# A change to a kernel

A Trainium2 kernel in Tile for eight cores. Each change is traced through the code before it is run; then its result is given, and at the end why.

## The inputs

From the reference program:

~~~python
kernel_name = 'mk_adaln_d1_jaxref_r8_597daf'
~~~

The reference program's inputs, by name, type and shape, before any split over the cores:

~~~text
L0_attn_x: bfloat16 [4, 512, 128]
L0_attn_emb_weight: bfloat16 [32, 16]
L0_attn_qkv_w: bfloat16 [3072, 128]
L0_attn_o_w: bfloat16 [128, 1024]
L0_ffn_router_w: bfloat16 [160, 128]
L0_ffn_expert_bias: bfloat16 [160]
L0_ffn_w_gate: bfloat16 [160, 64, 128]
L0_ffn_w_down: bfloat16 [160, 128, 64]
L0_ffn_w_gate_shared: bfloat16 [64, 128]
L0_ffn_w_down_shared: bfloat16 [128, 64]
L0_c: bfloat16 [4, 128]
L0_wmod: bfloat16 [128, 768]
~~~

## The kernel

This version passes the check below.

~~~python
import numpy as np
import ml_dtypes
from concourse import mybir
import concourse.bass as bass
BF = mybir.dt.bfloat16
F32 = mybir.dt.float32
I32 = mybir.dt.int32
AF = mybir.ActivationFunctionType
OP = mybir.AluOpType
AX = mybir.AxisListType
OKSUM = 128 * 32 + 16 * 512
LOWS = [0, 1, 2, 3, 4, 5, 6, 7, 8, 12, 16, 23, 32, 46, 64, 91]
def input_shard_spec():
    return {
        "L0_attn_x": (("core_a", "core_b"), None, None),
        "L0_c": (("core_a", "core_b"), None),
    }
def _bucket(rel):
    a = abs(rel)
    b = max(k for k in range(16) if LOWS[k] <= a)
    return b + (16 if rel > 0 else 0)
def _bias_select():
    d = np.zeros((2, 32, 512), np.float32)
    for half, s in ((0, 1), (1, -1)):
        far = 31 if s > 0 else 15
        for n in range(511):
            d[half, _bucket(s * (255 - n)), n] += 1.0
            d[half, far, n] -= 1.0
    return d
def kernel(tc, ins, outs):
    nc = tc.nc
    bf16 = ml_dtypes.bfloat16
    eye = np.eye(128, dtype=np.float32)
    c_sel = nc.inline_tensor(_bias_select().astype(bf16), name="c_sel")
    c_perm = nc.inline_tensor(np.stack([np.concatenate([eye[::-1], eye], 1), np.concatenate([eye, eye[::-1]], 1)]).astype(bf16), name="c_perm")
    c_eye = nc.inline_tensor(eye.astype(bf16), name="c_eye")
    c_selx = nc.inline_tensor(np.repeat(eye[0:32, 0:32], 64, axis=1).astype(bf16), name="c_selx")
    x = ins["L0_attn_x"]
    cv = ins["L0_c"]
    wmod = ins["L0_wmod"]
    qkv = ins["L0_attn_qkv_w"]
    o_w = ins["L0_attn_o_w"]
    emb = ins["L0_attn_emb_weight"]
    rw = ins["L0_ffn_router_w"]
    eb = ins["L0_ffn_expert_bias"]
    wg = ins["L0_ffn_w_gate"].rearrange("e i h -> (e i) h")
    wd = ins["L0_ffn_w_down"]
    wgs = ins["L0_ffn_w_gate_shared"]
    wds = ins["L0_ffn_w_down_shared"]
    b_dram = nc.dram_tensor("b_scr", [16, 512], F32)
    e_dram = nc.dram_tensor("e_scr", [16, 512], BF)
    c_dram = [nc.dram_tensor(f"c_scr{t}", [160, 128], BF) for t in range(2)]
    from contextlib import ExitStack
    ET = mybir.EngineType
    with ExitStack() as st:
        cst = st.enter_context(tc.sbuf_pool(name="cst", bufs=1))
        wrk = st.enter_context(tc.sbuf_pool(name="wrk", bufs=3))
        prg = st.enter_context(tc.sbuf_pool(name="prg", bufs=6))
        srg = st.enter_context(tc.sbuf_pool(name="srg", bufs=20))
        big = st.enter_context(tc.psum_pool(name="big", bufs=2))
        st.enter_context(tc.manual_schedule(engines={ET.PE, ET.Activation, ET.DVE, ET.Pool, ET.SP}))
        st_a = ExitStack()
        epl = st_a.enter_context(tc.sbuf_pool(name="epl", bufs=1))
        pp = st.enter_context(tc.psum_pool(name="pp", bufs=1))
        wup = cst.tile([128, 512], BF, name="wup")
        nc.vector.memset(wup[:], 0.0)
        pe_half = nc.tensor.snap(nc.tensor.partition_id() % 2)
        pe_t = [nc.tensor.snap(64 - 64 * pe_half), nc.tensor.snap(64 * pe_half)]
        xt = cst.tile([128, 4, 128], BF, name="xt")
        nc.sync.dma_start(out=xt[:], in_=x[0].rearrange("(a p) d -> p a d", p=128))
        cT = cst.tile([128, 1], BF, name="cT")
        nc.scalar.dma_start(out=cT[:], in_=cv.rearrange("o d -> d o"))
        nc.scalar.preload_act_table_set("natural_log_exp_and_others")
        sel = cst.tile([32, 2, 512], BF, name="sel")
        nc.gpsimd.dma_start(out=sel[:], in_=c_sel.rearrange("o p f -> p o f"))
        em = cst.tile([32, 16], BF, name="em")
        nc.gpsimd.dma_start(out=em[:], in_=emb[:, :])
        p_half = nc.gpsimd.snap(nc.gpsimd.partition_id() % 2)
        p_blk = [nc.gpsimd.snap(p_half * (3 - 2 * t) + t) for t in range(2)]
        perm = cst.tile([128, 256], BF, name="perm")
        nc.gpsimd.dma_start(out=perm[:], in_=c_perm[bass.ds(p_half, 1), :, :].rearrange("o p f -> p (o f)"))
        wm = cst.tile([128, 768], BF, name="wm")
        nc.sync.dma_start(out=wm[:], in_=wmod[:, :])
        wq = cst.tile([128, 3072], BF, name="wq")
        for j in range(3):
            nc.sync.dma_start_transpose(out=wq[:, 1024 * j:1024 * j + 1024].unsqueeze(1), in_=qkv[1024 * j:1024 * j + 1024, :])
        wgT = cst.tile([128, 10240], BF, name="wgT")
        wdT = cst.tile([128, 80, 128], BF, name="wdT")
        wdY = cst.tile([128, 80, 64], BF, name="wdY")
        owT = cst.tile([128, 8, 128], BF, name="owT")
        rwT = cst.tile([128, 160], BF, name="rwT")
        wgsT = cst.tile([128, 64], BF, name="wgsT")
        xres = cst.tile([128, 2, 128], BF, name="xres")
        def swap_a(eng, k0, k1):
            eng.tensor_copy(wdY[64:128, 8 * k0:8 * k1, :], wdT[0:64, 8 * k0:8 * k1, 64:128])
        def swap_b(eng, k):
            eng.tensor_copy(wdT[0:64, 8 * k:8 * k + 8, 64:128], wdT[64:128, 8 * k:8 * k + 8, 0:64])
            eng.tensor_copy(wdT[64:128, 8 * k:8 * k + 8, 0:64], wdY[64:128, 8 * k:8 * k + 8, :])
        def warm(pool, tag, n):
            wps = pool.tile([128, 512], F32, name="wps", tag=tag)
            for _ in range(n):
                nc.tensor.matmul(wps[:], lhsT=wup[:, 0:128], rhs=wup[:], start=True, stop=True)
        one_k = cst.tile([1, 128], BF, name="one_k")
        one_c = cst.tile([128, 1], F32, name="one_c")
        madd = cst.tile([128, 4], F32, name="madd")
        V = cst.tile([128, 4, 16, 65], BF, name="V")
        nc.vector.memset(one_k[:], 1.0)
        eps = cst.tile([128, 1], F32, name="eps")
        nc.vector.memset(eps[:], 1e-5)
        nhalf = cst.tile([128, 4], F32, name="nhalf")
        nc.vector.memset(nhalf[:], -0.5)
        nc.vector.memset(one_c[:], 1.0)
        nc.vector.memset(madd[:], 0.0)
        nc.vector.memset(madd[:, 1::2], 1.0)
        nc.vector.memset(V[:, :, :, 64:65], 1.0)
        cex = cst.tile([128, 1], F32, name="cex")
        crec = cst.tile([128, 1], F32, name="crec")
        sc32 = cst.tile([128, 1], F32, name="sc32")
        schl = cst.tile([128, 2], BF, name="schl")
        schl_b = cst.tile([128, 2, 128], BF, name="schl_b")
        modg = cst.tile([128, 2, 128], F32, name="modg")
        gsgn = cst.tile([128, 2, 128], F32, name="gsgn")
        gate = cst.tile([128, 2, 128], F32, name="gate")
        modc = cst.tile([128, 4], F32, name="modc")
        st1 = cst.tile([128, 4, 6], F32, name="st1")
        mv1 = cst.tile([128, 4, 2], F32, name="mv1")
        rs1 = cst.tile([128, 4], F32, name="rs1")
        xn = cst.tile([128, 4, 128], BF, name="xn")
        hT = cst.tile([128, 512], BF, name="hT")
        hTq = cst.tile([128, 256], BF, name="hTq")
        warm(big, "big", 3)
        e_ps = pp.tile([16, 512], F32, name="e_ps", tag="a")
        nc.tensor.matmul(e_ps[:], lhsT=em[:], rhs=sel[:, bass.ds(pe_half, 1), :].rearrange("p o f -> p (o f)"), start=True, stop=True)
        warm(big, "big", 1)
        e_sb = cst.tile([16, 512], BF, name="e_sb")
        nc.scalar.activation(cex[:], cT[:], AF.Exp, scale=-1.0)
        for a in range(4):
            nc.vector.bn_stats(st1[:, a, :], xt[:, a, :])
        for a in range(4):
            nc.vector.bn_aggr(mv1[:, a, :], st1[:, a, :])
        nc.vector.tensor_scalar(cex[:], cex[:], 1.0, None, OP.add)
        nc.vector.reciprocal(crec[:], cex[:])
        nc.vector.tensor_mul(sc32[:], cT[:], crec[:])
        nc.vector.tensor_copy(schl[:, 0:1], sc32[:])
        nc.vector.tensor_sub(schl[:, 1:2], sc32[:], schl[:, 0:1])
        nc.scalar.activation(rs1[:], mv1[:, :, 1], AF.Ln, bias=eps[:])
        nc.scalar.activation(rs1[:], rs1[:], AF.Exp, scale=-0.5)
        nc.scalar.activation(e_sb[:], e_ps[:], AF.Exp)
        nc.gpsimd.dma_start(out=e_dram[:, :], in_=e_sb[:])
        nc.gpsimd.tensor_scalar(schl_b[:], schl[:].unsqueeze(2).to_broadcast([128, 2, 128]), 2.0, None, OP.mult)
        modc_ps = pp.tile([128, 4], F32, name="modc_ps", tag="k")
        for n, j in enumerate((0, 1, 3, 4)):
            for z in range(2):
                nc.tensor.matmul(modc_ps[:, n:n + 1], lhsT=wm[:, 128 * j:128 * j + 128], rhs=schl[:, z:z + 1], start=(z == 0), stop=(z == 1))
        warm(big, "big", 1)
        wps = big.tile([128, 512], F32, name="wps", tag="big")
        nc.tensor.matmul(wps[:, 0:256], lhsT=wup[:, 0:128], rhs=wup[:, 0:256], start=True, stop=True)
        nmr = cst.tile([128, 1], F32, name="nmr")
        nc.vector.tensor_scalar(nmr[:], mv1[:, 3, 0:1], rs1[:, 3:4], -1.0, OP.mult, OP.mult)
        for a in range(3):
            nc.vector.tensor_scalar(xn[:, a, :], xt[:, a, :], mv1[:, a, 0:1], rs1[:, a:a + 1], OP.subtract, OP.mult)
        nc.scalar.activation(xn[:, 3, :], xt[:, 3, :], AF.Identity, scale=rs1[:, 3:4], bias=nmr[:])
        nc.vector.tensor_add(modc[:], modc_ps[:], madd[:])
        hq_ps = pp.tile([128, 256], F32, name="hq_ps", tag="q")
        h_ps = [pp.tile([128, 256], F32, name=f"h_ps{z}", tag="va"[z]) for z in range(2)]
        for a in range(4):
            xa = xn[:, bass.ds(pe_half * (3 - 2 * a) + a, 1), :].rearrange("p o d -> p (o d)")
            if a < 2:
                nc.tensor.matmul(hq_ps[:, 128 * a:128 * a + 128], lhsT=xa, rhs=perm[:, 128:256], start=True, stop=True)
            nc.tensor.matmul(h_ps[a // 2][:, 128 * (a % 2):128 * (a % 2) + 128], lhsT=xa, rhs=perm[:, 0:128], start=True, stop=True)
        warm(big, "big", 1)
        nc.scalar.activation(hTq[:], hq_ps[:], AF.Identity, scale=modc[:, 1:2], bias=modc[:, 0:1])
        for z in range(2):
            nc.vector.tensor_scalar(hT[:, 256 * z:256 * z + 256], h_ps[z][:], modc[:, 1:2], modc[:, 0:1], OP.mult, OP.add)
        idn = cst.tile([128, 128], BF, name="idn")
        nc.sync.dma_start(out=idn[:], in_=c_eye[:, :])
        idn32 = cst.tile([128, 128], F32, name="idn32")
        ebias = cst.tile([1, 160], BF, name="ebias")
        nc.sync.dma_start(out=ebias[:], in_=eb[:].unsqueeze(0))
        wds_n = cst.tile([128, 64], BF, name="wds_n")
        nc.sync.dma_start(out=wds_n[:], in_=wds[:, :])
        selx = cst.tile([32, 32, 64], BF, name="selx")
        nc.sync.dma_start(out=selx[:].rearrange("p e i -> p (e i)"), in_=c_selx[:, :])
        E = epl.tile([128, 16, 384], BF, name="E")
        base = e_dram[:, :]
        for g in range(4):
            src = bass.AP(base.tensor, 4 * g * 512, [[1, 128], [512, 4], [1, 384]])
            nc.sync.dma_start(out=E[:, 4 * g:4 * g + 4, :], in_=src)
        nc.sync.dma_start_transpose(out=owT[:], in_=o_w[:, :])
        nc.sync.dma_start_transpose(out=rwT[:].unsqueeze(1), in_=rw[:, :])
        nc.sync.dma_start_transpose(out=wgsT[:].unsqueeze(1), in_=wgs[:, :])
        nc.sync.dma_start_transpose(out=wgT[:].unsqueeze(1), in_=wg[:, :])
        wd_flat = wd[:, :, :]
        for k in (0, 40):
            nc.sync.dma_start_transpose(
                out=wdT[:, k:k + 40, :].rearrange("p k d -> p (k d)").unsqueeze(1),
                in_=bass.AP(wd_flat.tensor, 16384 * k, [[128, 5120], [1, 128]]))
        QT = cst.tile([128, 8, 256], BF, name="QT")
        KT = cst.tile([128, 8, 512], BF, name="KT")
        aT = cst.tile([128, 8, 2, 128], BF, name="aT")
        rec = cst.tile([128, 8, 2, 2, 1], F32, name="rec")
        Pt, Av, As, Tp, Sp = {}, {}, {}, {}, {}
        ORD = [(1, 0, 2, 3), (2, 1, 0, 3)]
        def evac(eng, out, in_):
            if eng is nc.scalar:
                nc.scalar.activation(out, in_, AF.Copy)
            else:
                eng.tensor_copy(out, in_)
        def proj_q(p, eng=nc.vector):
            q_ps = pp.tile([128, 256], F32, name="q_ps", tag="v" if p == 1 else "q")
            nc.tensor.matmul(q_ps[:], lhsT=wq[:, 128 * p:128 * p + 128], rhs=hTq[:], start=True, stop=True)
            evac(eng, QT[:, p, :], q_ps[:])
        def proj_k(p):
            k_ps = pp.tile([128, 512], F32, name="k_ps", tag="k")
            nc.tensor.matmul(k_ps[:], lhsT=wq[:, 1024 + 128 * p:1024 + 128 * p + 128], rhs=hT[:], start=True, stop=True)
            nc.vector.tensor_copy(KT[:, p, :], k_ps[:])
        def proj_v(a, g, eng, tag="v"):
            v_ps = pp.tile([128, 8, 64], F32, name="v_ps", tag=tag)
            nc.tensor.matmul(v_ps[:], lhsT=hT[:, 128 * a:128 * a + 128], rhs=wq[:, 2048 + 512 * g:2048 + 512 * g + 512], start=True, stop=True)
            pend.append((eng, V[:, a, 8 * g:8 * g + 8, 0:64], v_ps[:]))
        pend = []
        def evac_v():
            while pend:
                evac(*pend.pop(0))
        def scores(i, slots=range(4)):
            t, p = divmod(i, 8)
            if i not in Sp:
                Sp[i] = big.tile([128, 2, 4, 128], F32, name="s_ps", tag="big")
                Pt[i] = prg.tile([128, 2, 4, 128], BF, name="P", tag="p2")
            for s_ in slots:
                ka = ORD[t][s_]
                for h in range(2):
                    nc.tensor.matmul(
                        Sp[i][:, h, s_, :],
                        lhsT=KT[64 * h:64 * h + 64, p, 128 * ka:128 * ka + 128],
                        rhs=QT[64 * h:64 * h + 64, p, 128 * t:128 * t + 128], start=True, stop=True)
        def expo(i, a=0, b=4):
            nc.scalar.activation(Pt[i][:, :, a:b, :], Sp[i][:, :, a:b, :], AF.Exp, scale=0.125)
        def emul(i):
            t, p = divmod(i, 8)
            P = Pt[i]
            Eb = E[:, 2 * p:2 * p + 2, :].rearrange("p h (s q) -> p h s q", q=128)
            if i < 5:
                nc.gpsimd.tensor_mul(P[:, :, 0:2, :], P[:, :, 0:2, :], Eb[:, :, 0:2, :])
            elif t == 0:
                nc.gpsimd.tensor_mul(P[:, :, 0, :], P[:, :, 0, :], Eb[:, :, 0, :])
            else:
                nc.gpsimd.tensor_mul(P[:, :, 0, :], P[:, :, 0, :], Eb[:, :, 0, :])
        def emul_v(i):
            t, p = divmod(i, 8)
            P = Pt[i]
            Eb = E[:, 2 * p:2 * p + 2, :].rearrange("p h (s q) -> p h s q", q=128)
            b = 3 if t else 2
            nc.vector.tensor_mul(P[:, :, 1:b, :], P[:, :, 1:b, :], Eb[:, :, 1:b, :])
        def av_mm(i):
            t, p = divmod(i, 8)
            P = Pt[i]
            avb = pp.tile([128, 512], F32, name="av", tag="v" if i >= 5 and i % 2 else "a")
            av = avb[:, 0:130].rearrange("p (h d) -> p h d", h=2)
            Av[i] = av
            if i >= 5:
                nc.tensor.matmul(avb[:, 256:384], lhsT=wup[:, 0:128], rhs=wup[:, 0:128], start=True, stop=True)
            for h in range(2):
                for n, s_ in enumerate((3, 2, 1, 0)):
                    nc.tensor.matmul(av[:, h, :], lhsT=P[:, h, s_, :], rhs=V[:, ORD[t][s_], 2 * p + h, :], start=(n == 0), stop=(n == 3))
        def norm(i):
            t, p = divmod(i, 8)
            av = Av[i]
            nc.vector.reciprocal(rec[:, p, t], av[:, :, 64:65])
            As[i] = wrk.tile([128, 2, 64], BF, name="a_sb")
            nc.vector.tensor_mul(As[i][:], av[:, :, 0:64], rec[:, p, t].to_broadcast([128, 2, 64]))
        def transp_mm(i, a_sb):
            t_ps = pp.tile([128, 128], F32, name="t_ps", tag="q")
            nc.tensor.matmul(t_ps[:], lhsT=a_sb[:].rearrange("p h d -> p (h d)"), rhs=perm[:, 128:256], start=True, stop=True)
            Tp[i] = t_ps
        def transp_evac(i, eng):
            t, p = divmod(i, 8)
            evac(eng, aT[:, p, t, :], Tp[i][:])
        rw32 = cst.tile([128, 160], F32, name="rw32")
        wdsT = cst.tile([64, 128], BF, name="wdsT")
        spread = cst.tile([128, 2, 192], BF, name="spread")
        cntE = cst.tile([16, 1], F32, name="cntE")
        ejk = cst.tile([16, 512], BF, name="ejk")
        lok = cst.tile([128, 32], F32, name="lok")
        cnt = cst.tile([128, 1], F32, name="cnt")
        okf = cst.tile([1, 1], I32, name="okf")
        att, xps, lgp, cbp, acc, Su, Ct = {}, {}, {}, {}, {}, {}, {}
        def gates():
            modg_ps = pp.tile([128, 2, 128], F32, name="modg_ps", tag="a")
            for n, j in enumerate((2, 5)):
                for z in range(2):
                    nc.tensor.matmul(modg_ps[:, n, :], lhsT=schl_b[:, z, :], rhs=wm[:, 128 * j:128 * j + 128], start=(z == 0), stop=(z == 1))
            nc.scalar.activation(modg[:], modg_ps[:], AF.Copy)
        def gate_ops(k, z):
            if z == 0:
                nc.gpsimd.tensor_scalar(gsgn[:, k, :], modg[:, k, :], 0.0, -0.5, OP.is_ge, OP.add)
            if z == 1:
                nc.gpsimd.tensor_mul(gate[:, k, :], modg[:, k, :], gsgn[:, k, :])
            if z == 2:
                nc.gpsimd.tensor_scalar(gate[:, k, :], gate[:, k, :], 0.25, 2.0, OP.max, OP.mult)
            if z == 3:
                nc.gpsimd.tensor_mul(gate[:, k, :], gate[:, k, :], gsgn[:, k, :])
        def aside(i):
            if i in (1, 2, 3):
                gate_ops(0, i - 1)
            if i == 7:
                gate_ops(0, 3)
            if i == 10:
                nc.gpsimd.tensor_copy(rw32[:], rwT[:])
            if i in (5, 6):
                t = i - 5
                nc.gpsimd.tensor_copy(xres[:, t, :], xt[:, bass.ds(p_blk[t], 1), :].rearrange("p o d -> p (o d)"))
            if i == 8:
                nc.gpsimd.tensor_copy(idn32[:], idn[:])
            if i == 9:
                nc.gpsimd.memset(spread[:], 0.0)
                nc.gpsimd.tensor_copy(spread[:, :, 64:128], idn[:].rearrange("p (m r) -> p r m", r=2))
            if i == 8:
                ds_ps = pp.tile([64, 128], BF, name="ds_ps", tag="k")
                nc.tensor.transpose(ds_ps[:], wds_n[:], idn[:])
                nc.vector.tensor_copy(wdsT[:], ds_ps[:])
        x1 = cst.tile([128, 2, 128], F32, name="x1")
        st2 = cst.tile([128, 2, 6], F32, name="st2")
        mv2 = cst.tile([128, 2, 2], F32, name="mv2")
        rs2 = cst.tile([128, 2], F32, name="rs2")
        xn2 = cst.tile([128, 2, 128], F32, name="xn2")
        hhi = cst.tile([128, 2, 128], BF, name="hhi")
        hfu = cst.tile([128, 2, 128], F32, name="hfu")
        prb = cst.tile([128, 2, 160], F32, name="prb")
        prz = cst.tile([128, 2, 160], F32, name="prz")
        msk = prz
        mx8 = cst.tile([128, 2, 8], F32, name="mx8")
        sm = cst.tile([128, 2], F32, name="sm")
        rsm = cst.tile([128, 2], F32, name="rsm")
        cmb = cst.tile([128, 2, 160], BF, name="cmb")
        cbT = cst.tile([128, 2, 128], BF, name="cbT")
        cb0 = cst.tile([32, 2, 128], BF, name="cb0")
        ssh = cst.tile([64, 2, 128], BF, name="ssh")
        xsh = cst.tile([128, 2, 128], F32, name="xsh")
        xhl = cst.tile([128, 2, 2, 128], BF, name="xhl")
        NS = 16
        PICKED = (0,)
        def ptile(shape, dt, name):
            return pp.tile(shape, dt, name=name, tag="k")
        def oproj(t, ps):
            if t not in att:
                att[t] = pp.tile([128, 128], F32, name=f"att{t}", tag="ka"[t])
            for p in ps:
                nc.tensor.matmul(att[t][:], lhsT=aT[:, p, t, :], rhs=owT[:, p, :], start=(p == 0), stop=(p == 7))
        def x1_stage(t):
            nc.vector.tensor_mul(x1[:, t, :], att[t][:], gate[:, 0, :])
            nc.vector.tensor_add(x1[:, t, :], x1[:, t, :], xres[:, t, :])
            nc.vector.bn_stats(st2[:, t, :], x1[:, t, :])
            nc.vector.bn_aggr(mv2[:, t, :], st2[:, t, :])
        def rstd(t, eng):
            r = rs2[:, t:t + 1]
            if eng is nc.scalar:
                nc.scalar.activation(r, mv2[:, t, 1:2], AF.Ln, bias=eps[:])
                nc.scalar.activation(r, r, AF.Exp, scale=-0.5)
            else:
                nc.gpsimd.tensor_scalar(r, mv2[:, t, 1:2], 1e-5, None, OP.add)
                nc.gpsimd.tensor_tensor(r, r, nhalf[:, 0:1], OP.pow)
        def xn_stage(t):
            nc.vector.tensor_scalar(xn2[:, t, :], x1[:, t, :], mv2[:, t, 0:1], rs2[:, t:t + 1], OP.subtract, OP.mult)
        def x2_mm(t):
            xps[t] = ptile([128, 128], F32, f"x2_ps{t}")
            nc.tensor.transpose(xps[t][:], xn2[:, t, :], idn32[:])
        def x2_evac(t):
            nc.vector.tensor_scalar(hfu[:, t, :], xps[t][:], modc[:, 3:4], modc[:, 2:3], OP.mult, OP.add)
            nc.vector.tensor_copy(hhi[:, t, :], hfu[:, t, :])
        def lg_mm(t):
            lgp[t] = ptile([128, 160], F32, f"lg_ps{t}")
            nc.tensor.matmul(lgp[t][:], lhsT=one_k[:], rhs=ebias[:], start=True, stop=False)
            nc.tensor.matmul(lgp[t][:], lhsT=hfu[:, t, :], rhs=rw32[:], start=False, stop=True)
        def lg_post(t):
            nc.vector.max(mx8[:, t, :], lgp[t][:])
            nc.vector.match_replace(prz[:, t, :], mx8[:, t, :], lgp[t][:], -3.0e38)
        def mask(t):
            nc.vector.tensor_scalar(msk[:, t, :], prz[:, t, :], -2.9e38, None, OP.is_le)
        def probs(t):
            nc.scalar.activation(prb[:, t, :], lgp[t][:], AF.Tanh, scale=0.5)
        def cmb_vec(t):
            nc.vector.scalar_tensor_tensor(cmb[:, t, :], prb[:, t, :], 1.0, msk[:, t, :], OP.add, OP.mult, accum_out=sm[:, t:t + 1])
        def cmb_mm(t):
            cbp[t] = ptile([128, 2, 128], BF, f"cb_ps{t}")
            nc.tensor.transpose(cbp[t][:, 0, :], cmb[:, t, 2 * NS:160], idn[:])
            nc.tensor.transpose(cbp[t][0:32, 1, :], cmb[:, t, 0:2 * NS], idn[:])
        def cb_evac(t, eng=nc.sync):
            nc.vector.tensor_copy(cb0[:, t, :], cbp[t][0:32, 1, :])
            eng.dma_start(out=bass.AP(c_dram[t][:, :].tensor, 128 * 128, [[128, 16], [2048, 2], [1, 128]]), in_=cb0[:, t, :])
            nc.vector.tensor_copy(cbT[:, t, :], cbp[t][:, 0, :])
            eng.dma_start(out=bass.AP(c_dram[t][:, :].tensor, 0, [[128, 64], [8192, 2], [1, 128]]), in_=cbT[:, t, :])
        def fetch(t, c, eng=nc.sync):
            C = crg.tile([128, 16, 128], BF, name="C", tag="c4")
            Ct[t, c] = C
            for par in range(2):
                off = par * 8192 + (c - 1) * 2048 if c else 16384 + par * 2048
                src = bass.AP(c_dram[t][:, :].tensor, off, [[0, 64], [128, 16], [1, 128]])
                (nc.sync if par else eng).dma_start(out=C[64 * par:64 * par + 64, :, :], in_=src)
        Ups = {}
        def silu(t, g):
            nc.scalar.activation(Su[t, g][:], Ups[t, g][:], AF.Silu)
        def up(t, g, act=True):
            Su[t, g] = srg.tile([128, 8, 128], BF, name="S", tag="s2")
            u_ps = big.tile([128, 8, 128], F32, name="u_ps", tag="big")
            Ups[t, g] = u_ps
            for j in range(8):
                p = 8 * g + j
                nc.tensor.matmul(u_ps[:, j, :], lhsT=wgT[:, 128 * p:128 * p + 128], rhs=hhi[:, t, :], start=True, stop=True)
            if act:
                silu(t, g)
        csp = {}
        def pick(t, g):
            for z in range(2):
                cs_ps = pp.tile([128, 4, 128], F32, name="cs_ps", tag="qv"[z])
                csp[t, g, z] = cs_ps
                for j in range(4):
                    p = 8 * g + 4 * z + j
                    nc.tensor.matmul(cs_ps[:, j, :], lhsT=selx[:, 2 * p:2 * p + 2, :], rhs=cb0[:, t, :], start=True, stop=True)
        def weigh(t, g, zs=range(2)):
            S = Su[t, g]
            if t == 0 and g in PICKED:
                if (t, g, 0) not in csp:
                    pick(t, g)
                for z in zs:
                    cs_ps = csp[t, g, z]
                    nc.vector.tensor_mul(S[:, 4 * z:4 * z + 4, :], S[:, 4 * z:4 * z + 4, :], cs_ps[:])
            else:
                o = 8 * (g % 2)
                nc.vector.tensor_mul(S[:], S[:], Ct[t, g // 2][:, o:o + 8, :])
        def down(t, g):
            if g == 0:
                acc[t] = pp.tile([128, 128], F32, name=f"acc{t}", tag="ak"[t])
            for j in range(8):
                p = 8 * g + j
                nc.tensor.matmul(acc[t][:], lhsT=Su[t, g][:, j, :], rhs=wdT[:, p, :], start=(p == 0), stop=(p == 79))
        sps = {}
        def shared_up():
            sh_ps = ptile([64, 2, 128], F32, "sh_ps")
            nc.tensor.matmul(sh_ps[:], lhsT=wgsT[:], rhs=hhi[:], start=True, stop=True)
            nc.scalar.activation(ssh[:], sh_ps[:], AF.Silu)
        def shared_down():
            sps[0] = ptile([128, 2, 128], F32, "os_ps")
            for t in range(2):
                nc.tensor.matmul(sps[0][:, t, :], lhsT=ssh[:, t, :], rhs=wdsT[:], start=True, stop=True)
        def shared_add():
            nc.vector.tensor_mul(xsh[:], sps[0][:], gate[:, 1:2, :].to_broadcast([128, 2, 128]))
            nc.gpsimd.tensor_add(xsh[:], xsh[:], x1[:])
            nc.gpsimd.tensor_copy(xhl[:, 0, :, :], xsh[:])
            nc.gpsimd.tensor_sub(xhl[:, 1, :, :], xsh[:], xhl[:, 0, :, :])
            nc.vector.tensor_scalar(rsm[:], sm[:], 2e-9, 0.4, OP.add, OP.mult)
            nc.vector.reciprocal(rsm[:], rsm[:])
        def finish(t):
            yv, av, gv = yn[:, t, :], acc[t][:], gate[:, 1, :]
            yv, gv = [w.rearrange("p (d r) -> p d r", r=2) for w in (yv, gv)]
            nc.vector.scalar_tensor_tensor(yv, av.rearrange("p (r d) -> p d r", r=2), rsm[:, t:t + 1], gv, OP.mult, OP.mult)
        zps = {}
        def place(par, src, start, stop):
            for t in range(2):
                nc.tensor.matmul(zps[par][:], lhsT=spread[:, par, bass.ds(pe_t[t], 128)], rhs=src[:, t, :], start=start and t == 0, stop=stop and t == 1)
        def residual():
            for par in range(2):
                zps[par] = pp.tile([128, 128], F32, name="z_ps", tag="qv"[par])
                place(par, xhl[:, 0, :, :], True, False)
                place(par, xhl[:, 1, :, :], False, False)
        def interleave(yout):
            for par in range(2):
                place(par, yn, False, True)
                evac((nc.vector, nc.scalar)[par], yout[:, par, :], zps[par][:])
        def range_check(k):
            if k == 0:
                nc.vector.tensor_scalar(ejk[:], e_sb[:], 1e-10, None, OP.is_ge)
                nc.vector.scalar_tensor_tensor(ejk[:], e_sb[:], 1e10, ejk[:], OP.is_le, OP.mult, accum_out=cntE[:])
                recf = rec[:].rearrange("p a b c o -> p (a b c o)")
                nc.vector.tensor_scalar(lok[:], recf, 1e-30, None, OP.is_ge)
                nc.vector.scalar_tensor_tensor(lok[:], recf, 1e20, lok[:], OP.is_le, OP.mult, accum_out=cnt[:])
            else:
                ok_ps = ptile([1, 1], F32, "ok_ps")
                nc.tensor.matmul(ok_ps[:], lhsT=cnt[:], rhs=one_c[:], start=True, stop=False)
                nc.tensor.matmul(ok_ps[:], lhsT=cntE[:], rhs=one_c[0:16, :], start=False, stop=True)
                nc.vector.tensor_copy(okf[:], ok_ps[:])
        proj_q(0, nc.scalar)
        for z in range(2):
            k_ps = pp.tile([128, 256], F32, name="k_ps", tag="ka"[z])
            nc.tensor.matmul(k_ps[:], lhsT=wq[:, 1024:1152], rhs=hT[:, 256 * z:256 * z + 256], start=True, stop=True)
            nc.vector.tensor_copy(KT[:, 0, 256 * z:256 * z + 256], k_ps[:])
        proj_q(1)
        scores(0)
        expo(0)
        proj_k(1)
        proj_v(0, 0, nc.scalar, "a")
        proj_v(1, 0, nc.scalar)
        evac_v()
        emul(0)
        for i in range(16):
            if i > 0:
                expo(i)
            evac_v()
            if 4 <= i:
                transp_evac(i - 4, nc.vector if i < 12 else nc.scalar)
            if i < 6:
                proj_k(i + 2)
                proj_q(i + 2)
            if i + 1 < 16:
                scores(i + 1)
            if i >= 6:
                emul_v(i - 1)
            if i == 13:
                rstd(0, nc.scalar)
                xn_stage(0)
            if i == 14:
                lg_mm(0)
            if i == 11:
                oproj(0, range(8))
                x1_stage(0)
            if i == 0:
                gates()
            if i >= 2:
                av_mm(i - 2)
                if i == 13:
                    x2_mm(0)
                    x2_evac(0)
                if i == 14:
                    lg_post(0)
                    mask(0)
                if i == 15:
                    up(0, 0, False)
                norm(i - 2)
            if i >= 3:
                transp_mm(i - 3, As[i - 3])
            if i < 6:
                proj_v((2, 3, 0, 1, 2, 3)[i], (0, 0, 1, 1, 1, 1)[i], nc.vector if i == 0 else nc.scalar)
            if i > 0:
                emul(i)
            aside(i)
        A, B = 0, 1
        nc.scalar.preload_act_table_set("silu_and_others")
        probs(0)
        silu(A, 0)
        up(A, 1)
        cmb_vec(0)
        transp_evac(12, nc.vector)
        av_mm(14)
        emul_v(15)
        norm(14)
        cmb_mm(0)
        transp_mm(13, As[13])
        for z in range(4):
            gate_ops(1, z)
        cb_evac(0)
        transp_evac(13, nc.vector)
        up(A, 2)
        av_mm(15)
        norm(15)
        transp_mm(14, As[14])
        transp_evac(14, nc.vector)
        for k in range(2):
            swap_a(nc.gpsimd, k, k + 1)
            swap_b(nc.gpsimd, k)
        up(A, 3)
        transp_mm(15, As[15])
        transp_evac(15, nc.vector)
        oproj(1, range(7))
        range_check(0)
        up(A, 4)
        oproj(1, [7])
        x1_stage(1)
        st_a.close()
        crg = st.enter_context(tc.sbuf_pool(name="crg", bufs=8, reuse_waits="tile"))
        y = cst.tile([128, 2, 128], BF, name="y")
        yn = cst.tile([128, 2, 128], BF, name="yn")
        y2 = cst.tile([128, 2, 128], BF, name="y2")
        for c in range(5):
            fetch(A, c)
        rstd(1, nc.gpsimd)
        swap_a(nc.vector, 2, 5)
        for k in range(2, 5):
            swap_b(nc.gpsimd, k)
        up(A, 5)
        weigh(A, 0, [0])
        range_check(1)
        xn_stage(1)
        weigh(A, 0, [1])
        up(A, 6)
        up(A, 7)
        x2_mm(1)
        x2_evac(1)
        down(A, 0)
        lg_mm(1)
        probs(1)
        lg_post(1)
        up(A, 8)
        mask(1)
        cmb_vec(1)
        up(A, 9)
        cmb_mm(1)
        cb_evac(1)
        swap_a(nc.vector, 5, 10)
        for c in range(5):
            fetch(B, c)
        for k in range(5, 10):
            swap_b(nc.gpsimd, k)
        ops = {"u": up, "w": weigh, "d": down, "p": pick}
        seq = ("wA1 uB0 s0 wA2 wA3 uB1 dA1 s1 dA2 wA4 uB2 dA3 s2 wA5 uB3 dA4 wA6 uB4 dA5 wA7 uB5 dA6 uB6 dA7 wA8 uB7 wA9 uB8 dA8 wB0 uB9 dB0 wB1 dA9 dB1 "
               "wB2 wB3 dB2 wB4 dB3 wB5 dB4 wB6 dB5 wB7 dB6 wB8 dB7 wB9 r dB8 f0 dB9 f1")
        for w in seq.split():
            if w[0] in ops:
                ops[w[0]]("AB".index(w[1]), int(w[2]))
            elif w == "r":
                residual()
            elif w[0] == "s":
                (shared_up, shared_down, shared_add)[int(w[1])]()
            else:
                finish(int(w[1]))
        interleave(y)
        okv = nc.values_load(okf[0:1, 0:1], min_val=0, max_val=16384)
        with tc.If(okv < OKSUM):
            eb_ps = ptile([16, 512], F32, "eb_ps")
            nc.tensor.matmul(eb_ps[:], lhsT=em[:], rhs=sel[:, bass.ds(pe_half, 1), :].rearrange("p o f -> p (o f)"), start=True, stop=True)
            eb_sb = prg.tile([16, 512], F32, name="eb_sb", tag="p2")
            nc.vector.tensor_copy(eb_sb[:, 0:512], eb_ps[:])
            nc.sync.dma_start(out=b_dram[:, :], in_=eb_sb[:, 0:512])
            bbase = b_dram[:, :]
            for p in range(8):
                a_sb = [wrk.tile([128, 2, 64], BF, name="a_sb") for _ in range(2)]
                for h in range(2):
                    B = prg.tile([128, 512], F32, name="B", tag="p2")
                    nc.sync.dma_start(out=B[:, 0:384], in_=bass.AP(bbase.tensor, (2 * p + h) * 512, [[1, 128], [1, 384]]))
                    for qt in range(2):
                        f_ps = pp.tile([128, 512], F32, name="f_ps", tag="v")
                        nc.tensor.matmul(f_ps[:], lhsT=QT[64 * h:64 * h + 64, p, 128 * qt:128 * qt + 128], rhs=KT[64 * h:64 * h + 64, p, :], start=True, stop=True)
                        sf = prg.tile([128, 512], F32, name="sf", tag="p2")
                        nc.vector.tensor_scalar(sf[:, 0:512], f_ps[:], 0.125, None, OP.mult)
                        for a in range(2 + qt):
                            o = 128 * (1 - a + qt)
                            nc.vector.tensor_add(sf[:, 128 * a:128 * a + 128], sf[:, 128 * a:128 * a + 128], B[:, o:o + 128])
                        mxr = wrk.tile([128, 1], F32, name="mxr")
                        nc.vector.reduce_max(mxr[:], sf[:, 0:512], axis=AX.X)
                        nc.vector.tensor_scalar(mxr[:], mxr[:], -1.0, None, OP.mult)
                        lsum = wrk.tile([128, 1], F32, name="lsum")
                        pf = prg.tile([128, 1024], BF, name="pf", tag="p2")
                        nc.scalar.activation(pf[:, 0:512], sf[:, 0:512], AF.Exp, bias=mxr[:], accum_out=lsum[:])
                        nc.vector.reciprocal(lsum[:], lsum[:])
                        tp_ps = ptile([128, 512], BF, "tp_ps")
                        for a in range(4):
                            nc.tensor.transpose(tp_ps[:, 128 * a:128 * a + 128], pf[:, 128 * a:128 * a + 128], idn[:])
                        nc.vector.tensor_copy(pf[:, 512:1024], tp_ps[:])
                        fo_ps = pp.tile([128, 64], F32, name="fo_ps", tag="a")
                        for a in range(4):
                            nc.tensor.matmul(fo_ps[:], lhsT=pf[:, 512 + 128 * a:640 + 128 * a], rhs=V[:, a, 2 * p + h, 0:64], start=(a == 0), stop=(a == 3))
                        nc.vector.tensor_scalar(a_sb[qt][:, h, :], fo_ps[:], lsum[:], None, OP.mult)
                for qt in range(2):
                    transp_mm(8 * qt + p, a_sb[qt])
                    transp_evac(8 * qt + p, nc.vector)
            att.clear()
            for t in range(2):
                oproj(t, range(8))
                x1_stage(t)
                rstd(t, nc.gpsimd)
                xn_stage(t)
                x2_mm(t)
                x2_evac(t)
                lg_mm(t)
                lg_post(t)
                mask(t)
                probs(t)
                cmb_vec(t)
                cmb_mm(t)
                cb_evac(t)
            shared_up()
            shared_down()
            shared_add()
            for t in range(2):
                for g in range(10):
                    if g % 2 == 0:
                        fetch(t, g // 2)
                    csp.clear()
                    up(t, g)
                    weigh(t, g)
                    down(t, g)
            residual()
            for t in range(2):
                finish(t)
            interleave(y2)
            nc.gpsimd.tensor_copy(y[:], y2[:])
        every = cst.tile([128, 8, 256], BF, name="every")
        half = [every[64 * t:64 * t + 64] for t in range(2)]
        with tc.collective(replica_groups=[list(range(8))], shared_outs=[every[:]], sems=2) as cc:
            for t in range(2):
                cc.remote_dma_broadcast_einops(half[t], y[64 * t:64 * t + 64].rearrange("p t d -> p (t d)"), remote_sem=cc.sems[t], repeat="R p f -> S p R f")
            for t in range(2):
                cc.wait_inc(cc.sems[t], 16, acquire=[half[t]])
        for t in range(2):
            dst = bass.AP(outs[0][:, :, :].tensor, 128 * 128 * t, [[256, 64], [256 * 128, 8], [1, 256]])
            nc.sync.dma_start(out=dst, in_=every[64 * t:64 * t + 64, :, :])
~~~

## The check

Each version is built for the chip and then run in the instruction-level simulator with its race detector on. The run must end, and the outputs must be finite and agree with the reference within bounds. A version can fail by a data race, a semaphore race, a deadlock, NaN or inf, wrong values, a read of memory that it has not written, or a refusal by the build. The simulator fills memory that was never written with NaN and refuses most reads of bytes that still belong to an earlier tile. Tile gives a tile its slot at its first write; tiles of one tag take their slots in the order in which the code first writes them, while other ready work may be reordered; a deadlock over slots is found when the kernel is built.

## Change 1, to the kernel above

~~~diff
--- before.py
+++ after.py
@@ -276,7 +276,7 @@
         def transp_evac(i, eng):
             t, p = divmod(i, 8)
             evac(eng, aT[:, p, t, :], Tp[i][:])
-        rw32 = cst.tile([128, 160], F32, name="rw32")
+        hlo = cst.tile([128, 2, 128], BF, name="hlo")
         wdsT = cst.tile([64, 128], BF, name="wdsT")
         spread = cst.tile([128, 2, 192], BF, name="spread")
         cntE = cst.tile([16, 1], F32, name="cntE")
@@ -305,8 +305,6 @@
                 gate_ops(0, i - 1)
             if i == 7:
                 gate_ops(0, 3)
-            if i == 10:
-                nc.gpsimd.tensor_copy(rw32[:], rwT[:])
             if i in (5, 6):
                 t = i - 5
                 nc.gpsimd.tensor_copy(xres[:, t, :], xt[:, bass.ds(p_blk[t], 1), :].rearrange("p o d -> p (o d)"))
@@ -337,7 +335,7 @@
         cb0 = cst.tile([32, 2, 128], BF, name="cb0")
         ssh = cst.tile([64, 2, 128], BF, name="ssh")
         xsh = cst.tile([128, 2, 128], F32, name="xsh")
-        xhl = cst.tile([128, 2, 2, 128], BF, name="xhl")
+        xhl = cst.tile([128, 2, 128], BF, name="xhl")
         NS = 16
         PICKED = (0,)
         def ptile(shape, dt, name):
@@ -368,10 +366,12 @@
         def x2_evac(t):
             nc.vector.tensor_scalar(hfu[:, t, :], xps[t][:], modc[:, 3:4], modc[:, 2:3], OP.mult, OP.add)
             nc.vector.tensor_copy(hhi[:, t, :], hfu[:, t, :])
+            (nc.vector if t else nc.gpsimd).tensor_sub(hlo[:, t, :], hfu[:, t, :], hhi[:, t, :])
         def lg_mm(t):
             lgp[t] = ptile([128, 160], F32, f"lg_ps{t}")
             nc.tensor.matmul(lgp[t][:], lhsT=one_k[:], rhs=ebias[:], start=True, stop=False)
-            nc.tensor.matmul(lgp[t][:], lhsT=hfu[:, t, :], rhs=rw32[:], start=False, stop=True)
+            nc.tensor.matmul(lgp[t][:], lhsT=hhi[:, t, :], rhs=rwT[:], start=False, stop=False)
+            nc.tensor.matmul(lgp[t][:], lhsT=hlo[:, t, :], rhs=rwT[:], start=False, stop=True)
         def lg_post(t):
             nc.vector.max(mx8[:, t, :], lgp[t][:])
             nc.vector.match_replace(prz[:, t, :], mx8[:, t, :], lgp[t][:], -3.0e38)
@@ -428,10 +428,10 @@
             else:
                 o = 8 * (g % 2)
                 nc.vector.tensor_mul(S[:], S[:], Ct[t, g // 2][:, o:o + 8, :])
-        def down(t, g):
-            if g == 0:
+        def down(t, g, js=range(8)):
+            if g == 0 and js[0] == 0:
                 acc[t] = pp.tile([128, 128], F32, name=f"acc{t}", tag="ak"[t])
-            for j in range(8):
+            for j in js:
                 p = 8 * g + j
                 nc.tensor.matmul(acc[t][:], lhsT=Su[t, g][:, j, :], rhs=wdT[:, p, :], start=(p == 0), stop=(p == 79))
         sps = {}
@@ -445,9 +445,7 @@
                 nc.tensor.matmul(sps[0][:, t, :], lhsT=ssh[:, t, :], rhs=wdsT[:], start=True, stop=True)
         def shared_add():
             nc.vector.tensor_mul(xsh[:], sps[0][:], gate[:, 1:2, :].to_broadcast([128, 2, 128]))
-            nc.gpsimd.tensor_add(xsh[:], xsh[:], x1[:])
-            nc.gpsimd.tensor_copy(xhl[:, 0, :, :], xsh[:])
-            nc.gpsimd.tensor_sub(xhl[:, 1, :, :], xsh[:], xhl[:, 0, :, :])
+            nc.gpsimd.tensor_add(xhl[:], xsh[:], x1[:])
             nc.vector.tensor_scalar(rsm[:], sm[:], 2e-9, 0.4, OP.add, OP.mult)
             nc.vector.reciprocal(rsm[:], rsm[:])
         def finish(t):
@@ -455,17 +453,17 @@
             yv, gv = [w.rearrange("p (d r) -> p d r", r=2) for w in (yv, gv)]
             nc.vector.scalar_tensor_tensor(yv, av.rearrange("p (r d) -> p d r", r=2), rsm[:, t:t + 1], gv, OP.mult, OP.mult)
         zps = {}
-        def place(par, src, start, stop):
-            for t in range(2):
-                nc.tensor.matmul(zps[par][:], lhsT=spread[:, par, bass.ds(pe_t[t], 128)], rhs=src[:, t, :], start=start and t == 0, stop=stop and t == 1)
+        def place(par, src, t, start, stop):
+            nc.tensor.matmul(zps[par][:], lhsT=spread[:, par, bass.ds(pe_t[t], 128)], rhs=src[:, t, :], start=start, stop=stop)
         def residual():
             for par in range(2):
                 zps[par] = pp.tile([128, 128], F32, name="z_ps", tag="qv"[par])
-                place(par, xhl[:, 0, :, :], True, False)
-                place(par, xhl[:, 1, :, :], False, False)
+                for t in range(2):
+                    place(par, xhl, t, t == 0, False)
+                place(par, yn, 0, False, False)
         def interleave(yout):
             for par in range(2):
-                place(par, yn, False, True)
+                place(par, yn, 1, False, True)
                 evac((nc.vector, nc.scalar)[par], yout[:, par, :], zps[par][:])
         def range_check(k):
             if k == 0:
@@ -573,9 +571,6 @@
         for c in range(5):
             fetch(A, c)
         rstd(1, nc.gpsimd)
-        swap_a(nc.vector, 2, 5)
-        for k in range(2, 5):
-            swap_b(nc.gpsimd, k)
         up(A, 5)
         weigh(A, 0, [0])
         range_check(1)
@@ -583,16 +578,23 @@
         weigh(A, 0, [1])
         up(A, 6)
         up(A, 7)
+        down(A, 0, range(4))
         x2_mm(1)
         x2_evac(1)
-        down(A, 0)
+        down(A, 0, range(4, 8))
         lg_mm(1)
+        swap_a(nc.vector, 2, 5)
+        for k in range(2, 5):
+            swap_b(nc.gpsimd, k)
+        weigh(A, 1)
         probs(1)
         lg_post(1)
         up(A, 8)
         mask(1)
         cmb_vec(1)
         up(A, 9)
+        down(A, 1)
+        weigh(A, 2)
         cmb_mm(1)
         cb_evac(1)
         swap_a(nc.vector, 5, 10)
@@ -601,8 +603,8 @@
         for k in range(5, 10):
             swap_b(nc.gpsimd, k)
         ops = {"u": up, "w": weigh, "d": down, "p": pick}
-        seq = ("wA1 uB0 s0 wA2 wA3 uB1 dA1 s1 dA2 wA4 uB2 dA3 s2 wA5 uB3 dA4 wA6 uB4 dA5 wA7 uB5 dA6 uB6 dA7 wA8 uB7 wA9 uB8 dA8 wB0 uB9 dB0 wB1 dA9 dB1 "
-               "wB2 wB3 dB2 wB4 dB3 wB5 dB4 wB6 dB5 wB7 dB6 wB8 dB7 wB9 r dB8 f0 dB9 f1")
+        seq = ("uB0 s0 wA3 dA2 uB1 s1 wA4 dA3 uB2 wA5 s2 dA4 uB3 wA6 dA5 uB4 wA7 dA6 uB5 wA8 dA7 uB6 wA9 dA8 uB7 wB0 dA9 uB8 wB1 f0 uB9 dB0 wB2 dB1 "
+               "wB3 dB2 wB4 dB3 wB5 dB4 wB6 dB5 wB7 dB6 wB8 dB7 r wB9 dB8 dB9 f1")
         for w in seq.split():
             if w[0] in ops:
                 ops[w[0]]("AB".index(w[1]), int(w[2]))
@@ -678,9 +680,9 @@
                     up(t, g)
                     weigh(t, g)
                     down(t, g)
+            finish(0)
             residual()
-            for t in range(2):
-                finish(t)
+            finish(1)
             interleave(y2)
             nc.gpsimd.tensor_copy(y[:], y2[:])
         every = cst.tile([128, 8, 256], BF, name="every")
~~~

### Trace

1. The hunks, in order.
   - `rw32` goes (640 bytes per partition) and `hlo` [128, 2, 128] BF (512 bytes) arrives.
   - The `aside(10)` copy into `rw32` goes.
   - `xhl` shrinks from four 128-column blocks to two.
   - `x2_evac` gains a subtraction into `hlo`, on Pool for t=0 and on DVE for t=1.
   - `lg_mm` has three bf16 matmuls in tag "k".
   - `down` takes `js`.
   - `shared_add` writes `xhl` directly on Pool.
   - `place` takes one t. `residual` also places `yn` half 0 and `interleave` places half 1 (tags "q" and "v").
   - `swap_a`/`swap_b` for blocks 2 to 4 move after `lg_mm(1)`. `down(A,0)` is split, and `weigh(A,1)`, `down(A,1)` and `weigh(A,2)` move ahead of `seq`.
   - `seq` is rewritten. The fallback runs `finish(0)`, `residual()`, `finish(1)`.

2. Is a reader of `rw32` left? Its only reader was the old second matmul of `lg_mm`, now reading `rwT`. `rwT` is written by `nc.sync.dma_start_transpose(out=rwT[:].unsqueeze(1), in_=rw[:, :])`, long before i=14, and Tile gives PE the wait. The fallback calls the same function. No stale name remains.

3. `hlo` at t=0: `x2_evac(0)` at i=13 writes `hfu` and `hhi` on DVE, then Pool computes hfu - hhi. All three are SBUF, so Pool is legal; a float32 and a bf16 input with a bf16 output is an ordinary elementwise form. `lg_mm(0)` stands at i=14, after it.
   Could the fixed engine order close a cycle? Pool waits for DVE's `hhi`, which waits for PE's `x2_mm(0)`, issued after `av_mm(11)`. That needs `emul(11)`, already ahead of `hlo` on Pool, and `emul_v(11)`, issued at i=12. PE's `lg_mm(0)` waits only for this Pool entry. Pool's next entry, `emul(13)`, is not needed by it. No cycle.

4. `hlo` at t=1 runs on DVE, both inputs starting at partition 0, so the different-quadrant case in the Trainium skill's VectorE page does not arise. Same-engine read-after-write of `hhi` needs a semaphore there, and Tile supplies it.

5. The logits group: bias with `start=True, stop=False`, hhi with neither, hlo with `stop=True`. All write the same [128, 160] of one bank, 640 of 2048 bytes. The Trainium skill's PSUM page says the first clears the bits and later writes accumulate; nothing else starts in that bank between them. Numerically hhi + hlo keeps about 16 significant bits of `hfu`, and `rwT` was already bf16 when `rw32` copied it. The remaining error is around 2^-17 relative, well below the bf16 attention noise upstream. Expert selection is only exposed to ties that close.

6. `down(A, 0, range(4))`: g=0, js[0]=0, so `acc[0]` takes tag "a"; p=0 has start. `x2_mm(1)` then writes tag "k", another bank, and `range(4, 8)` has js[0]=4, so no new tile; p=4..7 accumulate. Last trip g=9, j=7 gives p=79 and stop. The previous "a" tenant, `att[1]`, was read by `x1_stage(1)` earlier. Group intact.

7. Are the swapped rows ready? `swap_a(nc.vector, 2, 5)` and the three `swap_b` calls now stand before `dA2`. `down(A,0)` and `down(A,1)` use wdT blocks 0..15, swapped earlier by k=0 and 1. Blocks 40..79 are swapped before `seq`, and `dA5` is inside it. Every down read follows its swap in program order.

8. Counting `seq` with the calls ahead of it. A weighs: 0, 1, 2 ahead, then 3..9. A downs: 0, 1 ahead, then 2..9, with wA3 before dA3 and wA9 before dA9. Ups: A0..9 ahead, uB0..uB9 each once. B weighs 0..9 and downs 0..9 each once: wB0 after uB7, wB2 after uB9, wB9 before dB9. Twenty `S` tiles in a 20-slot pool leave no reuse before the fallback.

9. Does the `crg` ring lock? Eight slots: A takes 5, B chunks 0..2 take 3. B chunk 3 needs A chunk 0 free; its last reader is `weigh(A,1)`, already ahead. B chunk 4 needs A chunk 1, last read by wA3. DVE reaches wA3 after the `cb_evac(1)` copies and `swap_a(5,10)`, none of which waits for a B fetch. SP's wait ends.

10. Does the early `down(A,1)` block PE? It precedes `cmb_mm(1)`, and waits for `weigh(A,1)`, which stands on DVE before `lg_post(1)` and needs only chunk 0 and silu(A,1). `lg_ps1` is then read by `probs(1)` and `lg_post(1)`, freeing "k" for `cb_ps1`. `weigh(A,2)` needs silu(A,2) and chunk 1 and does not depend on `cmb_mm(1)`. No cycle.

11. Tag "k" later: cb_ps1, sh_ps (s0), os_ps (s1), then `acc[1]` at dB0. `s2`, which reads os_ps, stands before dB0. Order holds.

12. `f0` reads `acc[0]` after dA9, `rsm` from s2, and gate; it writes `yn[:, 0, :]` before `r`. `r` then runs xhl t=0 (start), xhl t=1, yn t=0; `interleave` adds yn t=1 with stop after `f1`. `xhl` is fully written by s2's Pool add. Is any term lost or doubled? Four matmuls per parity, each half once. The "q" and "v" tenants before were the picks for A0, read by the early weighs.

13. Dropping the low half of `xhl` rounds the residual to bf16 before placement; `y` is bf16 as well, so this adds about one rounding of like size.

14. The fallback: `finish(0)` precedes `residual()` after both accumulations, then `finish(1)` and `interleave(y2)`. Rewrites of `yn` and `xhl` follow earlier PE reads and are tracked. SBUF use falls.

15. Weighing: the riskiest new access is PE's read of `yn` half 0 inside `residual`; it is closed by `f0` standing after `dA9` and before `r`. The residual doubt is numerical, from steps 5 and 13. The forecast is that the version passes.

Verdict before the run: it passes the check (chance of passing: 88 in 100).

### Result

The version passed the check.

## Why change 1 passed

A near version read memory that it had not written, or went out of bounds:

~~~text
concourse.bass_interp.WorkerFailure: Worker process crashed during simulation: 1 (exit code 1), 2 (exit code 1), 3 (exit code 1), 4 (exit code 1), 5 (exit code 1), 6 (exit code 1), 7 (exit code 1), 8 (exit code 1)
Worker 1 raised RuntimeError: Attempt to read data for sbuf tensor wdY_142 (id: 16) accessed memory that's uninitialized
(The other workers' errors are in this exception's `raised`, and on stderr.)
~~~

From that version to this one:

~~~diff
--- before.py
+++ after.py
@@ -572,6 +572,4 @@
             fetch(A, c)
         rstd(1, nc.gpsimd)
-        for k in range(2, 5):
-            swap_b(nc.gpsimd, k)
         up(A, 5)
         weigh(A, 0, [0])
@@ -587,4 +585,6 @@
         lg_mm(1)
         swap_a(nc.vector, 2, 5)
+        for k in range(2, 5):
+            swap_b(nc.gpsimd, k)
         weigh(A, 1)
         probs(1)
~~~

The fragile place is the half-swap of `wdT`, which the change moves. `swap_a` saves the half: `eng.tensor_copy(wdY[64:128, 8 * k0:8 * k1, :], wdT[0:64, 8 * k0:8 * k1, 64:128])`. `swap_b` first overwrites that source, then reads the save: `eng.tensor_copy(wdT[64:128, 8 * k:8 * k + 8, 0:64], wdY[64:128, 8 * k:8 * k + 8, :])`.

In this version `swap_a(nc.vector, 2, 5)` stands before the loop `for k in range(2, 5)`, so DVE's write of `wdY` blocks 16..39 precedes Pool's read and Tile orders the two engines. Both stand before `dA2`, the first `down` that reads block 16.

The near version moved only `swap_a` behind `lg_mm(1)` and left that loop after `rstd(1, nc.gpsimd)`. Only blocks 0..15 of `wdY` had been written by then, by k=0 and 1. The message names `wdY_142` as uninitialized. The second copy of `swap_b` is the only line that reads `wdY`, and k=2 is the first trip whose blocks were unwritten, so that copy is the reader, though the message names no instruction. The first copy of that `swap_b` also overwrites the half not yet saved, a fault that the message does not report.

The deciding rule is in the code and the check: a dependency follows the order in which the code writes the calls, and a `tensor_copy` that reads before any write is refused.

On a chip. No chip run of this version is shown, and a pass in the simulator leaves that open.

The trace in hindsight. The forecast was right. Step 7 came nearest: it placed every swap before the `down` that reads its blocks. It never set `swap_a` against `swap_b` through `wdY`, the order on which the near version failed, so that risk was left open.

One step is false. Step 3 says `lg_mm(0)` "waits only for this Pool entry"; it also needs DVE's `hhi` and DVE's reading of `x2_ps0` before tag "k" is free. Its conclusion stands.

The pass settles, in the simulator, the doubts of steps 5 and 13 about split logits and the single bf16 residual, and, when the kernel is built, the slot cycles of steps 9 and 10. Step 14's fallback has no printed run that shows it was taken.

To carry over. When a save-and-overwrite pair such as `swap_a` and `swap_b` is moved, check for the same blocks that the save still precedes both the read of the scratch and the overwrite of its source, besides checking the final reader.
